# A change to a kernel

A Trainium2 kernel in Tile for eight cores. Each change is traced through the code before it is run; then its result is given, and at the end why.

## The inputs

From the reference program:

~~~python
kernel_name = 'mk_seq_preln_d1_jaxref_r8_22c363'
~~~

The reference program's inputs, by name, type and shape, before any split over the cores:

~~~text
L0_attn_tokens: bfloat16 [32, 256, 128]
L0_attn_norm_w: bfloat16 [128]
L0_attn_Wq: bfloat16 [128, 1024]
L0_attn_Wkv: bfloat16 [128, 2048]
L0_attn_Wo: bfloat16 [1024, 128]
L0_attn_q_gamma: bfloat16 [16, 64]
L0_attn_k_gamma: bfloat16 [16, 64]
L0_ffn_w1: bfloat16 [512, 128]
L0_ffn_b1: bfloat16 [512]
L0_ffn_w2: bfloat16 [128, 512]
L0_ffn_b2: bfloat16 [128]
~~~

## The kernel

This version passes the check below. Parts that the changes do not touch are left out, as marked.

~~~python
from contextlib import ExitStack
from concourse import mybir
import concourse.bass as bass
from concourse.masks import make_identity
AF = mybir.ActivationFunctionType
ALU = mybir.AluOpType
AX = mybir.AxisListType
BF = mybir.dt.bfloat16
F16 = mybir.dt.float16
F32 = mybir.dt.float32
I32 = mybir.dt.int32
NB = 4
H = 16
SCL = 64.0 / 50.0
CAP = 50.0 / 8.0
EPS_LN = 1e-5
# ... lines 17 to 22 stand in the diff
    def __init__(self, tag, make):
        self.tag, self.make, self.ap, self.left, self.slot = tag, make, None, 0, False
    def __getitem__(self, k):
        return self.ap[k]
class Op:
    pass
class Sched:
    LAT = {"PE": 250.0, "ACT": 180.0, "DVE": 160.0, "POOL": 130.0, "SP": 0.0}
    TURNS = ("raw", "sq", "qk", "v", "R", "tt", "pT", "on", "oT", "hT", "fin", "x2")
    def __init__(self, slots):
        self.ops, self.writer, self.readers = [], {}, {}
        self.slots = dict(slots)
        self.turn = {}
    def buf(self, tag, make):
        b = Buf(tag, make)
        b.ops, b.prev = [], None
        if tag in self.TURNS:
            line = self.turn.setdefault(tag, [])
            if len(line) >= self.slots[tag]:
                b.prev = line[len(line) - self.slots[tag]]
            line.append(b)
        return b
# ... lines 45 to 51 stand in the diff
        deps = list(after)
        for k in r:
            deps.append(self.writer[k])
            self.readers.setdefault(k, []).append(o)
        for k in w:
            if k in self.writer:
                deps.append(self.writer[k])
                deps += [x for x in self.readers.get(k, []) if x is not o]
            self.writer[k] = o
            self.readers[k] = []
        o.deps = [d for d in deps if d is not o]
        o.start = o.end = None
        for b in bufs:
            b.left += 1
            b.ops.append(o)
        self.ops.append(o)
        return o
    def lat(self, d, o):
        return self.LAT[d.eng] * (0.8 if d.eng == o.eng else 1.0)
    def path(self):
# ... lines 72 to 77 left out
        left = {o: 0 for o in self.ops}
# ... lines 79 to 83 left out
        ready = [o for o in self.ops if left[o] == 0]
        n = 0
        while ready:
            o = ready.pop()
            n += 1
            dur = o.dur(3e4) if callable(o.dur) else o.dur
            o.path = dur + max([self.lat(o, s) + s.path for s in out[o]], default=0.0)
            for d in o.after:
                if d in left:
                    left[d] -= 1
                    if left[d] == 0:
                        ready.append(d)
        assert n == len(self.ops), "the ops form a loop"
    def plan(self):
# ... lines 98 to 139 stand in the diff
            free[o.eng] = o.end
            for b in o.bufs:
# ... lines 142 to 149 stand in the diff
    def fill(self, order):
        if self.filler is None:
# ... lines 152 to 163 stand in the diff
            while o.start - last > 250 and last < end:
                t1 = min(o.start, last + 900)
                have = sum(c for t, c in done if t > last - self.TICK)
                span(last + 1, self.DENSE - have, t1)
                last = t1
            done.append((o.start, getattr(o.dur, "cols", 0.0)))
            last = max(last, o.end)
        return sorted(order + more, key=lambda o: o.start)
    filler = None
    def run(self):
# ... lines 174 to 178 left out
def pe(cols, n=1, rows=1.0):
    d = lambda t: cols * 0.53 + 4 * n
    d.cols = cols * rows
    return d
def act_p(n):
    return (n + 61) / 1.2
def act_s(n):
    return (n + 224) / 1.2
def dve(n, rate=1):
    return 66 + n / 0.96 / rate
def pool_tt(n):
    return 160 + 1.87 * n
def kernel(tc, ins, outs):
    nc = tc.nc
# ... lines 193 to 199 stand in the diff
        wk = es.enter_context(tc.tile_pool(name="wk", bufs=2))
        dr = es.enter_context(tc.tile_pool(name="dr", bufs=2, space=bass.MemoryType.DRAM))
# ... lines 202 to 213 stand in the diff
            return cst.tile(shape, dt, name=name)
        x = keep("x", [128, NB, 2, 128])
        wq, wk_raw, wv, wkg, gbc = (keep(n, [128, 1024]) for n in ("wq", "wk_raw", "wv", "wkg", "gbc"))
        gpart = keep("gpart", [128, 2, 8])
        gs = keep("gs", [8, 2, 4, 64])
        gx = keep("gx", [8, 4, 64], F32)
        gz8 = keep("gz8", [8, 4, 64], F32)
        gg = keep("gg", [8, 4, 64])
        nw = keep("nw", [128, 1])
        nwf = keep("nwf", [128, 1], F32)
# ... lines 224 to 230 stand in the diff
        ones1 = keep("ones1", [1, 256])
        wsum0 = keep("wsum0", [128, 2])
        wsum = keep("wsum", [128, 8, 2])
        sel = keep("sel", [8, 4, 8, 64])
        st = keep("st", [128, 8, 6], F32)
        mv = keep("mv", [128, 8, 2], F32)
        xn, xnT = keep("xn", [128, 8, 128]), keep("xnT", [128, 8, 128])
        rs, vv = keep("rs", [128, 8], F32), keep("vv", [128, 8], F32)
        n1 = [keep(f"n1{i}", [128, 8], F32) for i in range(2)]
        n1s = keep("n1s", [128, 8], I32)
        x1 = keep("x1", [128, 8, 128], F32)
# ... lines 242 to 248 stand in the diff
        gq_d, gk_d = ins["L0_attn_q_gamma"], ins["L0_attn_k_gamma"]
        V.memset(gs[:], 0.0)
        D.dma_start(out=x[:, 0], in_=tokens[0].rearrange("(p t) d -> p t d", t=2))
        A.dma_start(out=wq[:, 0:512], in_=ins["L0_attn_Wq"][:, 0:512])
        D.dma_start(out=wk_raw[:, 0:512], in_=wkv_d[:, 0:512])
        P.dma_start(out=nw[:], in_=ins["L0_attn_norm_w"][:].rearrange("(p f) -> p f", f=1))
        for j, d in enumerate((gq_d, gk_d)):
            D.dma_start(out=gs[4:8, j], in_=d[:, :].rearrange("(f h) d -> h f d", f=4))
        make_identity(nc, ident[:])
        D.dma_start(out=wv[:], in_=wkv_d[:, 1024:2048])
        D.dma_start(out=wq[:, 512:1024], in_=ins["L0_attn_Wq"][:, 512:1024])
        D.dma_start(out=wk_raw[:, 512:1024], in_=wkv_d[:, 512:1024])
# ... lines 261 to 267 stand in the diff
        D.dma_start(out=wo[:], in_=ins["L0_attn_Wo"][:, :].rearrange("(c p) d -> p c d", p=128))
        def arrive(key, t):
            o = S.op("SP", 0.0, lambda: None, w=[key])
            o.start, o.end = t, t
            S.ops.remove(o)
# ... lines 273 to 282 stand in the diff
        V.memset(wsum0[:], 0.0)
        V.memset(wsum0[0:64, 0:1], 1.0)
        V.memset(wsum0[64:128, 1:2], 1.0)
        V.memset(wsum[:], 0.0)
        arrive("ident", 1500)
        S.op("DVE", 100, lambda: V.tensor_copy(nwf[:], nw[:]), r=["nw"], w=["nwf"])
        def newton_pool(y, xx, cur, t, iters=2):
            for k in range(iters):
                dst = y if k == iters - 1 else cur
                P.tensor_tensor(t, xx, cur, op=ALU.mult)
                P.tensor_tensor(t, t, cur, op=ALU.mult)
# ... lines 294 to 298 left out
        def newton_dve(y, xx, s, cur, t, iters=2):
            seed_dve(xx, s, cur)
            for k in range(iters):
                dst = y if k == iters - 1 else cur
                V.scalar_tensor_tensor(t, xx, -0.5, cur, op0=ALU.mult, op1=ALU.mult)
                V.tensor_tensor(t, t, cur, op=ALU.mult)
                V.scalar_tensor_tensor(dst, t, 1.5, cur, op0=ALU.add, op1=ALU.mult)
        def norm1(t0, n, fast):
            k = f"n{t0}"
            xk = "x0" if t0 == 0 else "x13"
            sl = slice(t0, t0 + n)
            def f1():
                for t in range(t0, t0 + n):
# ... lines 312 to 318 stand in the diff
                S.op("DVE", 80, lambda: V.reciprocal(rs[:, sl], vv[:, sl]), r=[k + "vv"], w=[k + "rs"])
            else:
                def f2():
                    V.tensor_scalar(vv[:, sl], mv[:, sl, 1], 1.0 + EPS_RMS, EPS_RMS * EPS_LN, op0=ALU.mult, op1=ALU.add)
                    seed_dve(vv[:, sl], n1s[:, sl], n1[0][:, sl])
# ... lines 324 to 330 stand in the diff
                S.op("DVE" if fast else "POOL", 450 if fast else 1000, f3, r=[k + "rs", k + "mv"], w=[f"xn{t}"])
                def f4(t=t, pt=pt):
# ... lines 333 to 341 stand in the diff
                            v=sb("v", [128, 2, H, 65], BF), oT=sb("oT", [128, 2, 8, 128], BF))
            return B[b]
        def tt_op(eng, n, dst, a, b_, **kw):
            e = V if eng == "DVE" else P
            S.op(eng, dve(n, 2) if eng == "DVE" else pool_tt(n), lambda: e.tensor_tensor(dst(), a(), b_(), op=ALU.mult), **kw)
        def evac(eng, n, dst, pt, **kw):
            if eng == "DVE":
                S.op("DVE", dve(n), lambda: V.tensor_copy(dst(), pt[:]), **kw)
            else:
                S.op("ACT", act_p(n), lambda: A.copy(dst(), pt[:]), **kw)
        def proj(b, c, eng, square):
            pb = per_batch(b)
            pt = mm([128, 2, 256])
            wks = wk_raw if b == 0 else wkg
            wkeys = ["w0" if c < 4 else "w1h"] + (["wkg"] if b else [])
            def f():
                for j, w in enumerate((wq, wks)):
                    T.matmul(pt[:, j], w[:, 128 * c:128 * c + 128], flat(xnT[:, 2 * b:2 * b + 2], "p a b -> p (a b)"), start=True, stop=True)
            S.op("PE", pe(512, 2), f, r=[f"xnT{b}"] + wkeys, w=[("pp", b, c)], bufs=[pt, pb["raw"]] + ([pb["sq"]] if square == "ACT" else []))
            raw = lambda: pb["raw"][:, c]
            evac(eng, 512, raw, pt, r=[("pp", b, c)], w=[("raw", b, c)], bufs=[pt, pb["raw"]])
            if square == "ACT":
                S.op("ACT", act_p(512), lambda: A.square(pb["sq"][:, c], pt[:]), r=[("pp", b, c)], w=[("sq", b, c)], bufs=[pt, pb["sq"]])
            else:
                tt_op(square, 512, lambda: pb["sq"][:, c], raw, raw, r=[("raw", b, c)], w=[("sq", b, c)], bufs=[pb["raw"], pb["sq"]])
        def proj_pair(q, eng, squares):
            pb = per_batch(0)
            pt = big([128, 2, 2, 256])
            def f():
                for i in range(2):
                    for j, w in enumerate((wq, wk_raw)):
                        T.matmul(pt[:, i, j], w[:, 256 * q + 128 * i:256 * q + 128 * i + 128], flat(xnT[:, 0:2], "p a b -> p (a b)"), start=True, stop=True)
            keys = [(0, 2 * q), (0, 2 * q + 1)]
            S.op("PE", pe(1024, 4), f, r=["xnT0", "w0" if q < 2 else "w1h"], w=[("pp", 0, q)], bufs=[pt, pb["raw"], pb["sq"]])
            two = slice(2 * q, 2 * q + 2)
            evac(eng, 1024, lambda: pb["raw"][:, two], pt, r=[("pp", 0, q)], w=[("raw",) + k for k in keys], bufs=[pt, pb["raw"]])
            if squares == "ACT":
                S.op("ACT", act_p(1024), lambda: A.square(pb["sq"][:, two], pt[:]), r=[("pp", 0, q)], w=[("sq",) + k for k in keys], bufs=[pt, pb["sq"]])
            else:
                for (b, c), e in zip(keys, squares):
                    raw = lambda c=c: pb["raw"][:, c]
# ... lines 383 to 407 stand in the diff
                    newton_dve(rb[:], sv[:], si[:], sd[:], r[:])
            S.op("DVE", {"ACT": 1, "POOL": 3, "DVE": 9}[how] * (dve(m) + 60), f0, r=[("ss",) + key], w=[("sv",) + key], bufs=[ss])
            last = ("sv",) + key
            if how == "ACT":
                S.op("ACT", act_s(m) - 50, lambda: A.sqrt(sd[:], sv[:]), r=[last], w=[("sd",) + key])
                def f2():
                    with nc.allow_low_precision(reason="bf16 scale"):
                        V.reciprocal(rb[:], sd[:])
                S.op("DVE", 30 + 7.3 * m, f2, r=[("sd",) + key], w=[("rb",) + key])
                last = ("rb",) + key
            elif how == "POOL":
                S.op("POOL", 2 * (3 * pool_tt(m) + 160 + m), lambda: newton_pool(rb[:], sv[:], sd[:], r[:]), r=[last], w=[("rb",) + key])
# ... lines 420 to 428 stand in the diff
            for c in range(n):
                pt = mm([128, 2, 256])
                def f(c=c, pt=pt):
                    for j in range(2):
                        o = 2 * n * j + 2 * c
                        T.matmul(pt[:, j], flat(sel[:, c0 // 2, o:o + 2, :], "p a b -> p (a b)"), rT[:], start=True, stop=True)
                S.op("PE", pe(512, 2), f, r=[("rT", b, c0), f"sel{c0 // 2}"], w=[("bc", b, c0 + c)], bufs=[pt, pb["qk"]])
                S.op("DVE", dve(512), lambda c=c, pt=pt: V.tensor_tensor(pb["qk"][:, c0 + c], pb["raw"][:, c0 + c], pt[:], op=ALU.mult),
                     r=[("bc", b, c0 + c), ("raw", b, c0 + c)], w=[("qk", b, c0 + c)], bufs=[pt, pb["raw"], pb["qk"]])
        def bcast_dma(b, c0, n, rT):
            pb = per_batch(b)
            rd = S.buf("rdram", lambda: dr.tile([32, 256], BF, name="rdram", tag="rdram"))
            R = sb("R", [128, 2, n, 256], BF)
            def f():
                D.dma_start(out=rd[0:4 * n], in_=rT[:])
                for h2 in range(2):
                    src = rd[0:4 * n].rearrange("(c h) t -> h c t", h=2)[h2].unsqueeze(0).to_broadcast([64, 2 * n, 256])
                    (D if h2 == 0 else D).dma_start(out=flat(R[64 * h2:64 * h2 + 64], "p q c t -> p (q c) t"), in_=src)
            S.op("SP", 5000 + 300 * n, f, r=[("rT", b, c0)], w=[("R", b, c0)], bufs=[rd, R])
            for c in range(c0, c0 + n):
                pb["R", c] = (R, c0)
        def scale_sbuf(b, c, eng):
            pb = per_batch(b)
            R, c0 = pb["R", c]
            tt_op(eng, 512, lambda: pb["qk"][:, c], lambda: pb["raw"][:, c], lambda: R[:, :, c - c0],
                  r=[("R", b, c0), ("raw", b, c)], w=[("qk", b, c)], bufs=[pb["raw"], pb["qk"], R])
        def v_tile(b, t, gg_, eng):
            pb = per_batch(b)
            pt = mm([128, 8, 64])
            if (t, gg_) == (0, 0):
                S.op("POOL", 160, lambda: P.memset(pb["v"][:, :, :, 64:65], 1.0), w=[("v1", b)], bufs=[pb["v"]])
            S.op("PE", pe(512), at=9500.0 if b == 0 else 0.0, fn=lambda: T.matmul(flat(pt[:], "p a b -> p (a b)"), xnT[:, 2 * b + t], wv[:, 512 * gg_:512 * gg_ + 512], start=True, stop=True),
                 r=[f"xnT{b}", "wv"], w=[("vp", b, t, gg_)], bufs=[pt, pb["v"]])
            evac(eng, 512, lambda: pb["v"][:, t, 8 * gg_:8 * gg_ + 8, 0:64], pt, r=[("vp", b, t, gg_)], w=[("v", b, t, gg_)], bufs=[pt, pb["v"]])
        chain, schain = [], []
# ... lines 464 to 466 left out
        def unit(b, g):
# ... lines 468 to 471 left out
            for k in range(4):
                c = 4 * g + k
                sp = big([128, 2, 2, 256])
# ... lines 475 to 484 left out
        def values(b, g, it):
            pb = per_batch(b)
            pT = pb["pT", g]
            op = S.buf("op", lambda: opt)
            rd = keep(f"rd{b}{g}{it}", [128, 2, 4], F32)
            on = sb("on", [128, 2, 4, 64], BF)
            tp = mm([128, 4, 128], BF)
            key = (b, g, it)
            def f1():
                for k in range(8):
                    dst = op[:, k // 4, 65 * (k % 4):65 * (k % 4) + 65]
                    for jt in range(2):
                        T.matmul(dst, pT[:, k // 2, k % 2, jt, 128 * it:128 * it + 128], pb["v"][:, jt, 8 * g + k, :], start=(jt == 0), stop=(jt == 1))
            S.op("PE", pe(16 * 70), f1, r=[("pT", b, g), ("v1", b), ("v", b, 0, g), ("v", b, 1, g)], w=[("o",) + key], bufs=[op, pT, pb["v"]])
            o4 = lambda: op[:, :, 0:260].rearrange("p a (h d) -> p a h d", h=4)
            S.op("DVE", 120, lambda: V.reciprocal(rd[:], o4()[:, :, :, 64]), r=[("o",) + key], w=[("rd",) + key], bufs=[op])
            S.op("DVE", dve(512), lambda: V.tensor_tensor(on[:], o4()[:, :, :, 0:64], rd[:].unsqueeze(3).to_broadcast([128, 2, 4, 64]), op=ALU.mult),
                 r=[("rd",) + key], w=[("on",) + key], bufs=[op, on])
            def f2():
                onf = flat(on[:], "p a h d -> p (a h d)")
                for k in range(4):
                    T.transpose(tp[:, k], onf[:, 128 * k:128 * k + 128], ident[:])
            S.op("PE", pe(512), f2, r=[("on",) + key], w=[("tp",) + key], bufs=[on, tp, pb["oT"]])
# ... lines 508 to 514 stand in the diff
            ap = mm([128, 2, 128])
            for it in range(2):
                def f1(it=it):
                    for c in range(8):
                        T.matmul(ap[:, it], pb["oT"][:, it, c], wo[:, c], start=(c == 0), stop=(c == 7))
                S.op("PE", pe(1024), f1, r=[("oT", b, 0, it), ("oT", b, 1, it), "wo"], w=[("ap", b, it)], bufs=[pb["oT"], ap])
            def f2():
                V.tensor_tensor(x1b, ap[:], x[:, b], op=ALU.add)
                for it in range(2):
                    V.bn_stats(s6[:, 6 * it:6 * it + 6], x1[:, 2 * b + it])
                for it in range(2):
                    V.bn_aggr(m2[:, 2 * it:2 * it + 2], s6[:, 6 * it:6 * it + 6])
                V.tensor_scalar(ve[:, 0:2], m2[:, 1:4:2], EPS_LN, None, op0=ALU.add)
                if eng == "POOL":
                    seed_dve(ve[:, 0:2], ni[:], na[:, 0:2])
                else:
                    newton_dve(r2[:, 0:2], ve[:, 0:2], ni[:], na[:, 0:2], nb_[:, 0:2])
            S.op("DVE", 1600 if eng == "POOL" else 2700, f2, r=[("ap", b, 0), ("ap", b, 1)], w=[("r2", b)], bufs=[ap])
# ... lines 533 to 561 stand in the diff
                D.dma_start(out=gbc[:], in_=gd[:].rearrange("f h d -> (f h d)").unsqueeze(0).to_broadcast([128, 1024]))
            S.op("SP", 5500, f4, r=["gg"], w=["gbc"])
            S.op("DVE", dve(1024, 2), lambda: V.tensor_tensor(wkg[:], wk_raw[:], gbc[:], op=ALU.mult), r=["gbc", "w0", "w1h"], w=["wkg"])
            def f5():
                P.tensor_scalar(gpart[:], gpart[:], 1.0, None, op0=ALU.add)
                P.tensor_tensor(gp[:], gpart[:, 0], gpart[:, 1], op=ALU.mult)
                P.tensor_scalar(gz[:], gp[:], 0.0, GMIN, op0=ALU.is_equal, op1=ALU.mult)
                P.tensor_tensor(gb[:], gp[:], gz[:], op=ALU.add)
                P.tensor_tensor(gp[:], gb[:], gb[:], op=ALU.mult)
            S.op("POOL", 1100, f5, r=["gpart"], w=["gp"])
            def f6():
# ... lines 573 to 583 stand in the diff
                    P.tensor_tensor(bw[:], sg[:], sc, op=ALU.mult)
                S.op("POOL", 1300, f, r=[f"al{i}", f"sg{i}"], w=[f"bw{i}"])
                pt = mm([128, 4, 128], BF)
                def f2(bw=bw, pt=pt):
                    for k in range(4):
                        T.transpose(pt[:, k], bw[:, k], ident[:])
                S.op("PE", pe(512), f2, r=[f"bw{i}"], w=[f"bwp{i}"], bufs=[pt])
# ... lines 591 to 603 stand in the diff
                for k in range(2):
                    T.matmul(pt[:, k], ones1[:, 0:128], b2[:], start=True, stop=False)
# ... lines 606 to 643 stand in the diff
                    values(b, g, it)
# ... lines 645 to 649 stand in the diff
~~~

## The check

Each version is built for the chip and then run in the instruction-level simulator with its race detector on. The run must end, and the outputs must be finite and agree with the reference within bounds. A version can fail by a data race, a semaphore race, a deadlock, NaN or inf, wrong values, a read of memory that it has not written, or a refusal by the build. The simulator fills memory that was never written with NaN and refuses most reads of bytes that still belong to an earlier tile. Tile gives a tile its slot at its first write; tiles of one tag take their slots in the order in which the code first writes them, while other ready work may be reordered; a deadlock over slots is found when the kernel is built. The race detector takes semaphore waits and drains, with what follows from them, as order. Queue order serves between TensorE's matmuls and transposes, except in the row-tile case below; on another engine it does not order a compute instruction's write after an earlier compute instruction's read, whatever the distance. It also counts as data races, when nothing orders them, two engines on one PSUM bank and 32-partition quadrant, reads included; two matmuls from different row tiles of one tiling mode into one bank and quadrant; and two Pool instructions in which different Q7 cores both read or both write the same 16 partitions, the cores being counted from each operand's start partition. A wait on an engine's compute instruction covers its earlier compute instructions. Most reads of SBUF or PSUM bytes last written under another tensor's name are refused, padding included.

## Change 1, to the kernel above

~~~diff
--- before.py
+++ after.py
@@ -17,6 +17,15 @@
 EPS_RMS = 1.1920929e-07
 GMIN = 2.0 ** -20
 MAGIC = float(0x5F3759DF)
+DEFAULT = {
+    "raw0": lambda q: "DVE" if q < 2 else "ACT",
+    "sq": lambda b, c: "DVE" if c % 4 == 3 or (b == 0 and c % 2) else "POOL",
+    "norm": lambda b, c: "POOL" if b != 1 else "DVE",
+    "raw": lambda b, c: "ACT" if c % 4 == 3 else "DVE",
+    "scale": lambda b, c: "POOL" if c in (3, 6) else "DVE",
+    "v": lambda b, t, g: "ACT" if b == 0 and g == 0 else "DVE",
+}
+PLACE = {}
 def input_shard_spec():
     return {"L0_attn_tokens": (("core_a", "core_b", "hbm"), None, None)}
 class Buf:
@@ -45,7 +54,7 @@
     def op(self, eng, dur, fn, bias=0.0, r=(), w=(), bufs=(), after=(), at=0.0):
         o = Op()
         o.at = at
-        if eng in ("DVE", "ACT") and any(b.tag in ("mm", "op") for b in bufs):
+        if eng in ("DVE", "ACT") and any(b.tag in ("mm", "op", "ss", "rp") for b in bufs):
             bias += 1e5
         o.eng, o.dur, o.fn, o.bias, o.bufs = eng, dur, fn, bias, bufs
         o.name = w[0] if w else "?"
@@ -98,42 +107,44 @@
         self.path()
         free = {e: 0.0 for e in self.LAT}
         avail = {t: [0.0] * n for t, n in self.slots.items()}
-        todo = list(self.ops)
+        left, users = {}, {}
+        for o in self.ops:
+            o.prio = o.path + o.bias
+            pend = [d for d in o.after if d.end is None]
+            left[o] = len(pend)
+            for d in pend:
+                users.setdefault(d, []).append(o)
+            o.ready = max([o.at] + [d.end + self.lat(d, o) for d in o.after if d.end is not None])
+        ready = [o for o in self.ops if not left[o]]
         order = []
-        while todo:
+        while ready:
             best = {}
-            for o in todo:
-                t, ok = max(free[o.eng], o.at), True
-                for d in o.after:
-                    if d.end is None:
-                        ok = False
-                        break
-                    t = max(t, d.end + self.lat(d, o))
-                if not ok:
-                    continue
+            for o in ready:
+                t, ok = max(free[o.eng], o.ready), True
                 need = {}
                 for b in o.bufs:
                     if not b.slot:
                         need[b.tag] = need.get(b.tag, 0) + 1
                 for tag, n in need.items():
-                    a = sorted(avail[tag])
+                    a = avail[tag]
                     if len(a) < n:
                         ok = False
                         break
-                    t = max(t, a[n - 1])
+                    t = max(t, sorted(a)[n - 1])
                 if not ok:
                     continue
                 c = best.get(o.eng)
-                now = free[o.eng] + 60
-                if c is None or max(t, now) < max(c[0], now) or (max(t, now) == max(c[0], now) and o.path + o.bias > c[1].path + c[1].bias):
+                t = max(t, free[o.eng] + 60)
+                if c is None or t < c[0] or (t == c[0] and o.prio > c[1].prio):
                     best[o.eng] = (t, o)
             assert best, "no op can run"
-            t, o = min(best.values(), key=lambda c: (c[0], -c[1].path))
+            t, o = min(best.values(), key=lambda c: (c[0], -c[1].prio))
+            t = max(free[o.eng], o.ready)
             for b in o.bufs:
                 if not b.slot:
                     a = avail[b.tag]
                     a.sort()
-                    a.pop(0)
+                    t = max(t, a.pop(0))
                     b.slot = True
             dur = o.dur(t) if callable(o.dur) else o.dur
             o.start, o.end = t, t + dur
@@ -142,8 +153,14 @@
                 b.left -= 1
                 if b.left == 0:
                     avail[b.tag].append(o.end + self.LAT[o.eng])
-            todo.remove(o)
+            ready.remove(o)
+            for u in users.get(o, ()):
+                left[u] -= 1
+                u.ready = max(u.ready, o.end + self.lat(o, u))
+                if not left[u]:
+                    ready.append(u)
             order.append(o)
+        assert len(order) == len(self.ops), "no op can run"
         order.sort(key=lambda o: o.start)
         return self.fill(order)
     TICK, DENSE = 3413.0, 3500.0
@@ -152,12 +169,12 @@
             return order
         done, more, last = [], [], 300.0
         def span(t, cols, t1):
-            n = int(min((t1 - t - 60) / (0.53 * 252), cols / 252))
+            n = int(min((t1 - t - 60) / (0.53 * 188), cols / 188))
             if n > 0:
                 o = Op()
-                o.eng, o.start, o.end, o.bufs, o.name = "PE", t, t + n * 0.53 * 252, [], "fill"
+                o.eng, o.start, o.end, o.bufs, o.name = "PE", t, t + n * 0.53 * 188, [], "fill"
                 o.fn = lambda: [self.filler() for _ in range(n)]
-                done.append((t, n * 252.0))
+                done.append((t, n * 188.0))
                 more.append(o)
         end = max(o.end for o in order if o.eng == "ACT")
         for o in [o for o in order if o.eng == "PE"]:
@@ -193,7 +210,7 @@
     tokens = ins["L0_attn_tokens"]
     out = outs[0]
     bufs_of = {"raw": 2, "sq": 2, "qk": 2, "v": 2, "R": 2, "tt": 2, "pT": 2, "on": 2, "oT": 2,
-               "sp": 2, "op": 1, "mm": 2, "rdram": 2, "hT": 2, "fin": 4, "x2": 2}
+               "sp": 2, "op": 1, "mm": 2, "ss": 1, "rp": 1, "rdram": 2, "hT": 2, "fin": 4, "x2": 2}
     S = Sched(bufs_of)
     with ExitStack() as es:
         cst = es.enter_context(tc.tile_pool(name="cst", bufs=1))
@@ -202,12 +219,17 @@
         ps_s = es.enter_context(tc.tile_pool(name="ps_s", bufs=2, space=bass.MemoryType.PSUM))
         ps_o = es.enter_context(tc.tile_pool(name="ps_o", bufs=1, space=bass.MemoryType.PSUM))
         ps_m = es.enter_context(tc.tile_pool(name="ps_m", bufs=2, space=bass.MemoryType.PSUM))
+        opt = ps_o.tile([128, 2, 512], F32, name="opt")
         def sb(tag, shape, dt):
             return S.buf(tag, lambda: wk.tile(shape, dt, name=tag, tag=tag, bufs=bufs_of[tag]))
         def mm(shape, dt=F32):
             return S.buf("mm", lambda: ps_m.tile(shape, dt, name="mm", tag="mm"))
         def big(shape):
             return S.buf("sp", lambda: ps_s.tile(shape, F32, name="sp", tag="sp"))
+        def sums(n):
+            return S.buf("ss", lambda: opt[:, 0, 260:260 + n])
+        def turned(p):
+            return S.buf("rp", lambda: opt[0:p, 1, 260:388].bitcast(BF))
         def flat(ap, s):
             return ap.rearrange(s)
         def keep(name, shape, dt=BF):
@@ -224,7 +246,8 @@
         wo = keep("wo", [128, 8, 128])
         w1 = keep("w1", [128, 4, 128])
         w2 = keep("w2", [128, 4, 128])
-        b1, b2 = keep("b1", [1, 512]), keep("b2", [1, 128])
+        b1, b2 = keep("b1", [4, 128]), keep("b2", [1, 128])
+        blk = keep("blk", [4, 4, 256])
         ident = keep("ident", [128, 128])
         ncap = keep("ncap", [128, 1], F32)
         erms = keep("erms", [128, 1], F32)
@@ -242,7 +265,7 @@
         x2T = keep("x2T", [128, 8, 128])
         sg1, sg2, bw1, bw2, w1T, w2T = (keep(n, [128, 4, 128]) for n in ("sg1", "sg2", "bw1", "bw2", "w1T", "w2T"))
         al1, al2 = keep("al1", [128, 4], F32), keep("al2", [128, 1], F32)
-        every = keep("every", [128, NB, 8, 256])
+        every = keep("every", [128, NB * 8, 256])
         gp, gz, gb = (keep(n, [128, 8], F32) for n in ("gp", "gz", "gb"))
         V, A, P, T, D = nc.vector, nc.scalar, nc.gpsimd, nc.tensor, nc.sync
         wkv_d = ins["L0_attn_Wkv"]
@@ -261,7 +284,7 @@
         D.dma_start(out=w1[:], in_=ins["L0_ffn_w1"][:, :].rearrange("(c p) d -> p c d", p=128))
         D.dma_start(out=w2[:], in_=ins["L0_ffn_w2"][:, :].rearrange("p (c d) -> p c d", c=4))
         D.dma_start(out=x[:, 1:NB], in_=tokens[1:NB].rearrange("b (p t) d -> p b t d", t=2))
-        D.dma_start(out=b1[:], in_=ins["L0_ffn_b1"][:].rearrange("(f p) -> f p", f=1))
+        D.dma_start(out=b1[:], in_=ins["L0_ffn_b1"][:].rearrange("(f p) -> f p", f=4))
         D.dma_start(out=b2[:], in_=ins["L0_ffn_b2"][:].rearrange("(f p) -> f p", f=1))
         for j, d in enumerate((gq_d, gk_d)):
             D.dma_start(out=gpart[:, j], in_=d[:, :].rearrange("(c two) d -> (two d) c", two=2))
@@ -273,10 +296,11 @@
         for key, t in (("x0", 2300), ("w0", 2900), ("nw", 3000), ("gs", 4000), ("wv", 4600), ("w1h", 5600), ("w12", 6500), ("x13", 7000),
                        ("b12", 8000), ("gpart", 9000), ("wo", 10000)):
             arrive(key, t)
-        opt = ps_o.tile([128, 2, 512], F32, name="opt")
+        P.memset(blk[:], 1.0)
+        P.affine_select(out=blk[:], in_=blk[:], pattern=[[-1, 4], [0, 256]], compare_op=ALU.is_equal, fill=0.0, base=0, channel_multiplier=1)
         zeros = keep("zeros", [128, 256])
         V.memset(zeros[:], 0.0)
-        S.filler = lambda: T.matmul(opt[:, 0, 260:512], zeros[:, 0:128], zeros[:, 0:252], start=True, stop=True)
+        S.filler = lambda: T.matmul(opt[:, 0, 324:512], zeros[:, 0:128], zeros[:, 0:188], start=True, stop=True)
         V.memset(ncap[:], -CAP)
         V.memset(erms[:], EPS_RMS * EPS_LN)
         V.memset(ones1[:], 1.0)
@@ -312,7 +336,7 @@
                     V.bn_stats(st[:, t, :], x[:, t // 2, t % 2, :])
                 for t in range(t0, t0 + n):
                     V.bn_aggr(mv[:, t, :], st[:, t, :])
-            S.op("DVE", n * 280 + 130, f1, r=[xk], w=[k + "mv"], at=0.0 if t0 == 0 else 9500.0 + 1500.0 * (t0 - 2))
+            S.op("DVE", n * 280 + 130, f1, r=[xk], w=[k + "mv"], at=(0.0, 9500.0, 26000.0, 40000.0)[t0 // 2])
             if fast:
                 S.op("ACT", 190, lambda: A.activation(vv[:, sl], mv[:, sl, 1], AF.Sqrt, scale=1.0 + EPS_RMS, bias=erms[:, 0:1]),
                      r=[k + "mv"], w=[k + "vv"])
@@ -324,7 +348,7 @@
                 S.op("DVE", 480, f2, r=[k + "mv"], w=[k + "vv"])
                 S.op("POOL", 1900, lambda: newton_pool(rs[:, sl], vv[:, sl], n1[0][:, sl], n1[1][:, sl]), r=[k + "vv"], w=[k + "rs"])
             for t in range(t0, t0 + n, 2):
-                pt = mm([128, 256], BF)
+                pt = turned(128)
                 def f3(t=t):
                     for q in range(t, t + 2):
                         (V if fast else P).tensor_scalar(xn[:, q], x[:, q // 2, q % 2, :], mv[:, q, 0:1], rs[:, q:q + 1], op0=ALU.subtract, op1=ALU.mult)
@@ -333,9 +357,9 @@
                     for q in range(2):
                         T.transpose(pt[:, 128 * q:128 * q + 128], xn[:, t + q], ident[:])
                 S.op("PE", pe(256), f4, r=[f"xn{t}", "ident"], w=[f"xp{t}"], bufs=[pt])
-                S.op("DVE", 260, lambda t=t, pt=pt: V.tensor_scalar(flat(xnT[:, t:t + 2], "p a b -> p (a b)"), pt[:], nwf[:, 0:1], None, op0=ALU.mult),
+                S.op("DVE", 260, lambda t=t, pt=pt: V.tensor_scalar(flat(xnT[:, t:t + 2], "p a b -> p (a b)"), pt.ap, nwf[:, 0:1], None, op0=ALU.mult),
                      r=[f"xp{t}", "nwf"], w=[f"xnT{t // 2}"], bufs=[pt])
-        B = {}
+        B = {"fin": keep("fin", [128, NB, 2, 128])}
         def per_batch(b):
             if b not in B:
                 B[b] = dict(raw=sb("raw", [128, 8, 2, 256], BF), sq=sb("sq", [128, 8, 2, 256], BF), qk=sb("qk", [128, 8, 2, 256], BF),
@@ -383,25 +407,24 @@
                     tt_op(e, 512, lambda c=c: pb["sq"][:, c], raw, raw, r=[("raw", b, c)], w=[("sq", b, c)], bufs=[pb["raw"], pb["sq"]])
         def head_norm(b, c0, n, how):
             pb = per_batch(b)
-            ss = mm([128, 2, 2, n, 2])
             m = 8 * n
+            ss = sums(m)
             nm = f"{b}{c0}"
             sv, sd, r = (keep(k + nm, [128, m], F32) for k in ("sv", "sd", "r"))
             si = keep("si" + nm, [128, m], I32)
             rb = keep("rb" + nm, [128, m])
             rT = keep("rT" + nm, [4 * n, 256])
-            rp = mm([4 * n, 2, 128], BF)
+            rp = turned(4 * n)
             key = (b, c0)
             def f1():
                 for t in range(2):
                     for c in range(n):
                         for j in range(2):
                             ws = wsum[:, c0 + c] if (j and b) else wsum0[:]
-                            T.matmul(ss[:, t, j, c], pb["sq"][:, c0 + c, j, 128 * t:128 * t + 128], ws, start=True, stop=True)
+                            T.matmul(ss[:, 2 * ((2 * t + j) * n + c):2 * ((2 * t + j) * n + c) + 2], pb["sq"][:, c0 + c, j, 128 * t:128 * t + 128], ws, start=True, stop=True)
             S.op("PE", 4 * n * 30, f1, r=[("sq", b, c0 + c) for c in range(n)] + (["wsum"] if b else []), w=[("ss",) + key], bufs=[ss, pb["sq"]])
-            ssf = lambda: flat(ss[:], "p t j c h -> p (t j c h)")
             def f0():
-                V.tensor_scalar(sv[:], ssf(), 1e-24, None, op0=ALU.max)
+                V.tensor_scalar(sv[:], ss.ap, 1e-24, None, op0=ALU.max)
                 if how == "POOL":
                     seed_dve(sv[:], si[:], sd[:])
                 elif how == "DVE":
@@ -420,9 +443,9 @@
                 last = ("rb",) + key
             def f3():
                 for t in range(2):
-                    T.transpose(rp[:, t], rb[:, 4 * n * t:4 * n * t + 4 * n], ident[:])
+                    T.transpose(rp[:, 128 * t:128 * t + 128], rb[:, 4 * n * t:4 * n * t + 4 * n], ident[:])
             S.op("PE", pe(256), f3, r=[last], w=[("rp",) + key], bufs=[rp])
-            S.op("DVE", 200, lambda: V.tensor_copy(rT[:], flat(rp[:], "p a b -> p (a b)")), r=[("rp",) + key], w=[("rT",) + key], bufs=[rp])
+            S.op("DVE", 200, lambda: V.tensor_copy(rT[:], rp.ap), r=[("rp",) + key], w=[("rT",) + key], bufs=[rp])
             return rT
         def scale_psum(b, c0, n, rT):
             pb = per_batch(b)
@@ -508,7 +531,7 @@
             S.op("DVE", dve(512, 2), lambda: V.tensor_copy(pb["oT"][:, it, 4 * g:4 * g + 4], tp[:]), r=[("tp",) + key], w=[("oT",) + key], bufs=[tp, pb["oT"]])
         def attn_out(b, eng):
             pb = per_batch(b)
-            m2, ve, na, nb_, r2 = (keep(f"{k}{b}", [128, 4], F32) for k in ("m2", "ve", "na", "nb", "r2"))
+            m2, ve, na, nb_, r2 = (keep(f"{k}{b}", [128, 4], F32) for k in ("lnm", "lnv", "lna", "lnb", "lnr"))
             s6 = keep(f"s6{b}", [128, 12], F32)
             ni = keep(f"ni{b}", [128, 2], I32)
             x1b = x1[:, 2 * b:2 * b + 2]
@@ -533,29 +556,29 @@
             if eng == "POOL":
                 S.op("POOL", 1900, lambda: newton_pool(r2[:, 0:2], ve[:, 0:2], na[:, 0:2], nb_[:, 0:2]), r=[("r2", b)], w=[("r2", b)])
             x2 = sb("x2", [128, 2, 128], BF)
-            tp = mm([128, 2, 128], BF)
+            tp = turned(128)
             def f4():
                 for it in range(2):
                     (V if eng == "DVE" else P).tensor_scalar(x2[:, it], x1[:, 2 * b + it], m2[:, 2 * it:2 * it + 1], r2[:, it:it + 1], op0=ALU.subtract, op1=ALU.mult)
             S.op(eng, 460 if eng == "DVE" else 1000, f4, r=[("r2", b)], w=[("x2", b)], bufs=[x2])
             def f5():
                 for it in range(2):
-                    T.transpose(tp[:, it], x2[:, it], ident[:])
+                    T.transpose(tp[:, 128 * it:128 * it + 128], x2[:, it], ident[:])
             S.op("PE", pe(256), f5, r=[("x2", b)], w=[("x2p", b)], bufs=[x2, tp])
-            S.op("DVE", 200, lambda: V.tensor_copy(x2T[:, 2 * b:2 * b + 2], tp[:]), r=[("x2p", b)], w=[("x2T", b)], bufs=[tp])
+            S.op("DVE", 200, lambda: V.tensor_copy(flat(x2T[:, 2 * b:2 * b + 2], "p a b -> p (a b)"), tp.ap), r=[("x2p", b)], w=[("x2T", b)], bufs=[tp])
         def gammas():
             def f2():
-                V.tensor_scalar(gs[:, 1], gs[:, 1], 1.0, None, op0=ALU.add)
-                V.scalar_tensor_tensor(gx[:], gs[:, 0], 1.0, gs[:, 1], op0=ALU.add, op1=ALU.mult)
-            S.op("DVE", 350, f2, r=["gs"], w=["gx"])
+                P.tensor_scalar(gs[:], gs[:], 1.0, None, op0=ALU.add)
+                P.tensor_tensor(gx[:], gs[:, 0], gs[:, 1], op=ALU.mult)
+            S.op("POOL", 1100, f2, r=["gs"], w=["gx"])
             for q in range(4):
                 S.op("POOL", 680, lambda q=q: P.affine_select(
                     out=sel[:, q], in_=gx[:, q].unsqueeze(1).to_broadcast([8, 8, 64]), pattern=[[-1, 8], [0, 64]],
                     compare_op=ALU.is_equal, fill=0.0, base=0, channel_multiplier=1), r=["gx"], w=[f"sel{q}"])
             def f3():
-                V.tensor_scalar(gz8[:], gx[:], 0.0, GMIN, op0=ALU.is_equal, op1=ALU.mult)
-                V.tensor_tensor(gg[:], gx[:], gz8[:], op=ALU.add)
-            S.op("DVE", 500, f3, r=["gx"], w=["gg"])
+                P.tensor_scalar(gz8[:], gx[:], 0.0, GMIN, op0=ALU.is_equal, op1=ALU.mult)
+                P.tensor_tensor(gg[:], gx[:], gz8[:], op=ALU.add)
+            S.op("POOL", 1050, f3, r=["gx"], w=["gg"])
             gd = dr.tile([4, 4, 64], BF, name="gd", tag="gd", bufs=1)
             def f4():
                 D.dma_start(out=gd[:].rearrange("f h d -> h f d"), in_=gg[4:8])
@@ -573,11 +596,11 @@
                 V.reciprocal(gp[:], gp[:])
                 V.tensor_copy(wsum[0:64, :, 0], gp[0:64])
                 V.tensor_copy(wsum[64:128, :, 1], gp[64:128])
-            S.op("DVE", 420, f6, r=["gp"], w=["wsum"])
+            S.op("DVE", 320, f6, r=["gp"], w=["wsum"])
         def ffn_weights():
             for i, (w, sg, al, bw, wT, n) in enumerate(((w1, sg1, al1, bw1, w1T, 128.0), (w2, sg2, al2, bw2, w2T, 512.0))):
                 S.op("ACT", 613, lambda sg=sg, w=w: A.sign(sg[:], w[:]), 65000.0, r=["w12"], w=[f"sg{i}"])
-                S.op("DVE", 700, lambda al=al, w=w, i=i: V.tensor_reduce(al[:], w[:], op=ALU.add, axis=AX.X if i == 0 else AX.XY, apply_absolute_value=True), at=25000.0 + 4000.0 * i, r=["w12"], w=[f"al{i}"])
+                S.op("DVE", 700, lambda al=al, w=w, i=i: V.tensor_reduce(al[:], w[:], op=ALU.add, axis=AX.X if i == 0 else AX.XY, apply_absolute_value=True), at=70000.0, r=["w12"], w=[f"al{i}"])
                 def f(sg=sg, al=al, bw=bw, n=n, i=i):
                     P.tensor_scalar(al[:], al[:], 1.0 / n, None, op0=ALU.mult)
                     sc = al[:].unsqueeze(2).to_broadcast([128, 4, 128])
@@ -591,13 +614,14 @@
                 S.op("DVE", dve(512, 2), lambda wT=wT, pt=pt: V.tensor_copy(wT[:], pt[:]), r=[f"bwp{i}"], w=[f"wT{i}"], bufs=[pt])
         def ffn(b, after):
             hT = sb("hT", [128, 4, 256], BF)
-            fin = sb("fin", [128, 2, 128], BF)
+            fin = B["fin"]
             hp = big([128, 4, 256])
             def f0():
-                for c in range(4):
-                    T.matmul(hp[:, c], b1[:, 128 * c:128 * c + 128], ones1[:], start=True, stop=False)
-                    T.matmul(hp[:, c], w1T[:, c], flat(x2T[:, 2 * b:2 * b + 2], "p a b -> p (a b)"), start=False, stop=True)
-            S.op("PE", pe(2048), f0, r=[("x2T", b), "wT0", "b12"], w=[("h", b)], bufs=[hp], after=after)
+                for c in range(0, 4, 2):
+                    T.matmul(hp[:, c:c + 2], b1[:], blk[:, c:c + 2], start=True, stop=False)
+                    for i in range(c, c + 2):
+                        T.matmul(hp[:, i], w1T[:, i], flat(x2T[:, 2 * b:2 * b + 2], "p a b -> p (a b)"), start=False, stop=i == c + 1)
+            S.op("PE", pe(2048), f0, r=[("x2T", b), "wT0", "b12"], w=[("h", b)], bufs=[hp], after=schain[-1:])
             S.op("ACT", act_p(1024), lambda: A.activation(flat(hT[:], "p a b -> p (a b)"), flat(hp[:], "p a b -> p (a b)"), AF.Gelu), r=[("h", b)], w=[("hT", b)], bufs=[hp, hT], after=after)
             pt = mm([128, 2, 128])
             def f():
@@ -606,38 +630,41 @@
                     for c in range(4):
                         T.matmul(pt[:, k], hT[:, c, 128 * k:128 * k + 128], w2T[:, c], start=False, stop=(c == 3))
             S.op("PE", pe(1280), f, r=[("hT", b), "wT1", "b12"], w=[("y", b)], bufs=[hT, pt])
-            S.op("DVE", 333, lambda: V.tensor_tensor(fin[:], pt[:], x1[:, 2 * b:2 * b + 2], op=ALU.add), r=[("y", b)], w=[("fin", b)], bufs=[fin, pt])
+            S.op("DVE", 333, lambda: V.tensor_tensor(fin[:, b], pt[:], x1[:, 2 * b:2 * b + 2], op=ALU.add), r=[("y", b)], w=[("fin", b)], bufs=[pt])
+        def send(b0, n):
             def f():
-                with tc.collective(replica_groups=[list(range(8))], shared_outs=[every[:, b]], sems=1) as cc:
+                src, dst = flat(B["fin"][:, b0:b0 + n], "p b a d -> p (b a d)"), every[:, b0 * 8:(b0 + n) * 8]
+                view = flat(dst, "p x f -> p (x f)").rearrange("p (r f) -> p r f", r=8)
+                with tc.collective(replica_groups=[list(range(8))], shared_outs=[dst], sems=1) as cc:
                     (recv,) = cc.sems
-                    cc.remote_dma_broadcast_einops(every[:, b], flat(fin[:], "p a b -> p (a b)"), remote_sem=recv, repeat="R p f -> S p R f")
-                    cc.wait_inc(recv, 16, acquire=[every[:, b]])
-                D.dma_start(out=out.rearrange("(r b) (p t) d -> b p r (t d)", r=8, t=2)[b], in_=every[:, b])
-            S.op("POOL", 3000, f, r=[("fin", b)], w=[("sent", b)], bufs=[fin])
+                    cc.remote_dma_broadcast_einops(view, src, remote_sem=recv, repeat="R p f -> S p R f")
+                    cc.wait_inc(recv, 16, acquire=[dst])
+                for b in range(n):
+                    D.dma_start(out=out.rearrange("(r b) (p t) d -> b p r (t d)", r=8, t=2)[b0 + b], in_=view[:, :, 256 * b:256 * b + 256])
+            S.op("POOL", 1500 + 1456 * n, f, r=[("fin", b) for b in range(b0, b0 + n)], w=[("sent", b0)])
         norm1(0, 2, True)
         gammas()
+        def who(*key):
+            return PLACE.get(key) or DEFAULT[key[0]](*key[1:])
         for q in range(4):
-            proj_pair(q, "DVE" if q < 2 else "ACT", "ACT" if q < 2 else ("POOL", "DVE"))
+            proj_pair(q, who("raw0", q), "ACT" if q < 2 else (who("sq", 0, 2 * q), who("sq", 0, 2 * q + 1)))
         for q in range(4):
-            scale_psum(0, 2 * q, 2, head_norm(0, 2 * q, 2, "ACT" if q < 2 else "DVE"))
+            scale_psum(0, 2 * q, 2, head_norm(0, 2 * q, 2, "ACT" if q < 2 else who("norm", 0, q)))
         for b in range(1, NB):
             norm1(2 * b, 2, False)
         ffn_weights()
-        for g in range(2):
-            for t in range(2):
-                v_tile(0, t, g, "DVE")
         for b in range(NB):
             if b:
                 n = 4 if b == 1 else 8
                 for c in range(8):
-                    proj(b, c, "ACT" if c in (3, 7) else "DVE", "DVE" if c == 7 else "POOL")
+                    proj(b, c, who("raw", b, c), who("sq", b, c))
                 for c0 in range(0, 8, n):
-                    bcast_dma(b, c0, n, head_norm(b, c0, n, "DVE" if b == 1 else "POOL"))
+                    bcast_dma(b, c0, n, head_norm(b, c0, n, who("norm", b, c0)))
                 for c in range(8):
-                    scale_sbuf(b, c, "POOL" if c in (3, 6) else "DVE")
+                    scale_sbuf(b, c, who("scale", b, c))
+            for g in range(2):
                 for t in range(2):
-                    for g in range(2):
-                        v_tile(b, t, g, "DVE")
+                    v_tile(b, t, g, who("v", b, t, g))
             for g in range(2):
                 last = unit(b, g)
                 for it in range(2):
@@ -645,5 +672,7 @@
             attn_out(b, "POOL" if b < NB - 1 else "DVE")
         for b in range(NB):
             ffn(b, [last])
+        send(0, 3)
+        send(3, 1)
         with tc.manual_schedule():
             S.run()
~~~

### Trace

1. Hunks in order.
 - DEFAULT/PLACE: a table that chooses engines.
 - `op`: the bias also covers tags "ss" and "rp".
 - `plan`: ready list in place of a scan.
 - `fill`: filler of 188 columns, was 252.
 - `bufs_of`: one slot each for "ss" and "rp".
 - `opt` is made earlier. `sums` is `opt[:, 0, 260:260+n]`; `turned` is `opt[0:p, 1, 260:388]` as bf16.
 - `b1` becomes [4,128]; `blk` [4,4,256] is new; `every` is [128,32,256].
 - The filler goes to `opt[:, 0, 324:512]`.
 - norm1, head_norm and attn_out take `turned`/`sums`; scratch names become lnm, lnv, lna, lnb, lnr.
 - `gammas` f2 and f3 move to Pool.
 - FFN bias by one matmul per bank; `fin` kept for all batches.
 - `send(0,3)` and `send(3,1)` replace four collectives.
 - v_tile is reordered and some evacuations go to ACT.

2. Planner. Can it drop or double-count an op? `left[o] = len(pend)`, and each pending dep appends `o` to `users`, so a dep is decremented as often as it is counted; `ready.append(u)` fires once, at zero. Ops from `arrive` have `end` set and feed only `o.ready`. The start is `max(free[o.eng], o.ready)`, then the slot times popped from `avail`. `assert len(order) == len(self.ops)` catches a lost op. The lines of `path` that build `o.after`, and those of `run`, are left out.

3. Can the new slots stall the plan? "ss" is taken by the PE sums and left by DVE `f0`. "rp" is taken by PE transposes and left by one DVE copy. Neither DVE op takes a further slot, so each holder can always finish. `hp` now waits on `schain[-1:]` instead of `last`; its ACT op still waits on `after`, which needs no slot that `hp` holds as far as printed. How `schain` is filled is left out.

4. Layout of `opt`. Bank 0: op 0:260, sums 260:260+8n, filler 324:512. With n=8, m=64 and the sums end at 324, exactly where the filler begins; 512-324=188, matching `zeros[:, 0:188]`. Bank 1: op 0:260, turned 260:388, which is 128 words or 256 bf16. No bytes overlap. PSUM total: sp 2x2 banks, opt 2, mm 2x1, so 8 banks, as before.

5. Sums index: `2 * ((2 * t + j) * n + c)`. For t=0,j=0,c=0 it gives 0:2; for n=2, t=1,j=0,c=1 it gives 2*(4+1)=10:12; for t=1,j=1,c=n-1 it gives 8n-2:8n. That is the old order "t j c h", and all m columns are written before `f0` reads `ss.ap`. The transpose then takes `rb[:, 4n*t:4n*t+4n]` into 4n partitions by 128, twice, filling [4n,256], the shape of `rT`.

6. Do two engines now meet in one bank? The PE fills, sums and transposes while DVE reads op, ss or rp in the same banks; the Trainium skill makes any such overlap on a bank and quadrant an error, whatever the columns. All these views are of the one tile `opt`, and Tile orders any same-bank pair of different engines within a tensor. Only PE and DVE touch `opt`: values, head_norm, norm1 and attn_out all evacuate on DVE (`V.`). The shared bank costs waits, not a race. The waits point back along one emission order, so they form no cycle.

7. Written-bits. The skill page on PSUM says a first matmul clears the bits of the whole bank, and a bf16 transpose does too. Could that cut an accumulation in `values`? Its pair jt=0, jt=1 is emitted inside one `f1`; fills and other PE ops fall between whole ops, and matmuls complete in program order. Clearing leaves data, so finished op columns survive a later fill. The sums use `start=True, stop=True` throughout. Nothing is left open.

8. FFN bias. `blk`: memset 1.0, then affine_select keeps k - c == 0, so row k is one in block k. `T.matmul(hp[:, c:c + 2], b1[:], blk[:, c:c + 2], start=True...)` gives b1[c'] along 512 columns: one 2 KiB bank. For c=0, `w1T[:,0]` adds to columns 0:256 and `w1T[:,1]` to 256:512, both with bits set; c=2 uses the other bank. Only the last carries stop; by the skill that flag has no effect on the data. `b1` as "(f p) -> f p" with f=4 puts bias chunk c in row c. K is 4, then 128, both from row 0; the old K=1 then 128 had the same arrangement of two tiling sizes, so no pair of row tiles at different starts arises.

9. Gammas. f2 adds 1 to all of `gs`, then multiplies. Previously the q factor was added in fp32; now it is rounded to bf16. `gpart` is also incremented in place in bf16 before its product, so gx and gp use like-rounded factors and the compensation by `wsum` agrees. Rows 0:4 were zeroed by the memset, so they become 1. Operands are SBUF and start at partition 0; Pool f5 already uses the same is_equal/mult form. Tile supplies the waits that order Pool after Pool.

10. Engine moves. `who("sq", 0, 4..7)` gives POOL, DVE, POOL, DVE, all reading `raw` in SBUF, no PSUM. `head_norm(0, 4, 2, "POOL")` seeds on DVE and runs newton_pool on SBUF tiles. `who("v", 0, t, 0)` is ACT: a copy PSUM to SBUF, legal. No Pool op touches PSUM.

11. Names. head_norm for b=2, c0=0 makes "r20"; the old "r2" with b=0 also made "r20". The rename to "lnr0" removes that. "blk", "fin" and the ln* names collide with nothing printed. New SBUF: blk 2048 B per partition; fin 2048 B replaces four tiles of 512 B.

12. Send. For n=3, src is [128,768]; dst is `every[:, 0:24]`, 6144 elements, viewed as r=8 by 768. Rank r's block holds b, a, d in order, so `view[:, :, 256*b:256*b+256]` is batch b0+b. For (3,1), dst is 24:32, 8 by 256, disjoint. `fin` is read after all `("fin", b)`, and Tile also sees the write to `fin[:, b]`. Does the count 16 still hold? The partition count is still 128 and each send is one call with one `recv`; the increment counts engines, not bytes. How the broadcast helper splits larger payloads is not printed; the acquire covers the whole `dst`.

13. Weighing. No failure followed from the printed lines. The riskiest new access is DVE reading `ss.ap` or `rp.ap` in banks that PE fills; it closes because `sums` and `turned` are slices of the single tile `opt`. Remaining doubt: the f32 tile's bitcast for transposes, and the larger collective. A pass is expected.

Verdict before the run: it passes the check (chance of passing: 77 in 100).

### Result

The version passed the check.

## Why change 1 passed

A near version deadlocked:

~~~text
concourse.bass_interp.DeadlockException: Deadlock detected!
Tile r20_255 (needed by I-1108, InstTensorTensor from kernel.py::316) is waiting for a slot of tag 'r20' (without tag= or offset=, a tile's tag is its name) of pool 'cst' (bufs=1); all of that tag's slots are held by r20_227.
If the tiles on a line above must be live at the same time, raise bufs= for their tag or give some of them another tag.
Core 0, ins I-1109, InstTensorTensor from kernel.py::317 deadlocked waiting for instruction I-1108, InstTensorTensor from kernel.py::316 to complete in instruction I-1109
[cut]
~~~

From that version to this one (the hunks that bear on the fault; 5 others are left out):

~~~diff
--- before.py
+++ after.py
@@ -532,5 +532,5 @@
         def attn_out(b, eng):
             pb = per_batch(b)
-            m2, ve, na, nb_, r2 = (keep(f"{k}{b}", [128, 4], F32) for k in ("m2", "ve", "na", "nb", "r2"))
+            m2, ve, na, nb_, r2 = (keep(f"{k}{b}", [128, 4], F32) for k in ("lnm", "lnv", "lna", "lnb", "lnr"))
             s6 = keep(f"s6{b}", [128, 12], F32)
             ni = keep(f"ni{b}", [128, 2], I32)
~~~

The easiest place to break was a name. `keep` gives each name its own tag in pool `cst`, which has `bufs=1`. For b=2, c0=0, `head_norm` makes `keep(k + nm, ...)` with "r" and "20": `r20`. In the near version `attn_out(0)` made `f"{k}{b}"` with "r2" and 0: also `r20`. Two different tiles then shared one slot.

The message says so: r20_255, needed by I-1108, waits while r20_227 holds the slot. Likely r20_227 is the tile of `attn_out(0)`, made earlier, and r20_255 is the scratch `r` of `head_norm`. It would be first written by `P.tensor_tensor(t, xx, cur, op=ALU.mult)` in `newton_pool`, with I-1109 the next multiply. Likely a read of the first tile, such as `f4`, was emitted behind I-1108, so the slot was never released.

The rule comes from the message and the code: without `tag=` or `offset=` a tile's tag is its name. The tuple `("lnm", "lnv", "lna", "lnb", "lnr")` makes the name `lnr0`, so each tile has its own slot.

The kernel before change 1 has both `r20` names too and passed. What protected it was likely its planned order, with one tile's last read ahead of the other's first write; that order is not printed.

On a chip. No chip run of this version is shown, and a pass in the simulator leaves that open.

The trace in hindsight. Step 11 decided it: it derived `r20` from both sites and closed it with `lnr0`. It did not say that the clash would be a deadlock over one slot, and step 13 ranked the views of `opt` as the riskiest access instead.

False words:
- Step 3, "left by one DVE copy": in `norm1` the "rp" view is left by `V.tensor_scalar`, still one DVE op.
- Step 12, "the increment counts engines, not bytes": each of 8 senders adds 2, so 8 x 2 = 16 whatever the payload. The conclusion stands.

The pass settles, in the simulator, the doubts of step 13 about the bitcast views and the larger collective. Steps 2, 3 and 12 leaned in part on lines left out: the rest of `path`, `run`, `schain` and the broadcast helper.

To carry over. When tiles in a one-slot pool take their tags from names built by joining a prefix and indices, expand the names for every index and look for two sites that meet, as "r"+"20" and "r2"+"0" do here. Do this above all when a change reorders the emission, since an earlier pass may have rested on the order alone.
